# Overlapping the work between the two GCN layers with the tail of the first GCN aggregation, and a three-engine drain loop after it

A Trainium2 kernel in raw Bass, reviewed for correctness before it was run.

## The reference

~~~python
import numpy as np
import jax
import jax.numpy as jnp
def _softmax(x, axis=-1):
    return jax.nn.softmax(x, axis=axis)
def _gelu(x):
    return jax.nn.gelu(x, approximate=True)
def _silu(x):
    return jax.nn.silu(x)
def _sigmoid(x):
    return jax.nn.sigmoid(x)
def _layernorm(x, axis=-1, eps=1e-05):
    m = jnp.mean(x, axis=axis, keepdims=True)
    v = jnp.var(x, axis=axis, keepdims=True)
    return (x - m) / jnp.sqrt(v + eps)
def _scatter_add(tgt, idx, src, axis=0):
    return tgt.at[idx].add(src)
def _segment_sum(src, seg, n):
    return jax.ops.segment_sum(src, seg, n)
kernel_name = 'mk_gnn_preln_d2_gnn_r8_27dfb2'
def setup_inputs(seed: int=0):
    np.random.seed(seed)
    _w = jnp.asarray
    def _rec_inputs():
        import jax
        import jax.numpy as jnp
        _gk = jax.random.key(seed)
        x = -0.0002117 + 1 * jax.random.normal(jax.random.fold_in(_gk, 1), (6250, 512), jnp.float32)
        src = jax.random.randint(jax.random.fold_in(_gk, 2), (100000,), 0, 6250, jnp.int32)
        dst = jnp.minimum((6250 * jax.random.uniform(jax.random.fold_in(_gk, 3), (100000,)) ** 2.0).astype(jnp.int32), 49999)
        _o = jnp.argsort(dst, stable=True)
        src = src[_o]
        dst = dst[_o]
        return (x, src, dst)
    x, src, dst = _rec_inputs()
    def _L0_gnn_setup():
        import jax, jax.numpy as jnp
        import numpy as np
        N = 6250
        E = 50000
        IN_FEATS = 512
        HEADS = 8
        OUT_FEATS = 64
        NEG_SLOPE = 0.2
        key = jax.random.key(seed)
        ks = jax.random.split(key, 12)
        HF = HEADS * OUT_FEATS
        s = 1.0 / np.sqrt(IN_FEATS)
        inp = {'feat': jax.random.normal(ks[0], (N, IN_FEATS), dtype=jnp.float32), 'src': jax.random.randint(ks[1], (E,), 0, N, dtype=jnp.int32), 'dst': jax.random.randint(ks[2], (E,), 0, N, dtype=jnp.int32), 'W_src': jax.random.normal(ks[3], (IN_FEATS, HF), dtype=jnp.float32) * s, 'b_src': jax.random.normal(ks[4], (HF,), dtype=jnp.float32) * 0.01, 'W_dst': jax.random.normal(ks[5], (IN_FEATS, HF), dtype=jnp.float32) * s, 'b_dst': jax.random.normal(ks[6], (HF,), dtype=jnp.float32) * 0.01, 'W_val': jax.random.normal(ks[7], (IN_FEATS, HF), dtype=jnp.float32) * s, 'b_val': jax.random.normal(ks[8], (HF,), dtype=jnp.float32) * 0.01, 'attn_l': jax.random.normal(ks[9], (HEADS, OUT_FEATS), dtype=jnp.float32) * 0.1, 'attn_r': jax.random.normal(ks[10], (HEADS, OUT_FEATS), dtype=jnp.float32) * 0.1}
        return inp
    _L0_gnn_all = _L0_gnn_setup()
    _L0_gnn_in = {k: v for k, v in _L0_gnn_all.items() if k in ('W_src', 'b_src', 'W_dst', 'b_dst', 'W_val', 'b_val', 'attn_l', 'attn_r')}
    del _L0_gnn_all
    def _L1_gnn_setup():
        import jax, jax.numpy as jnp
        import numpy as np
        N_NODES = 6250
        N_EDGES = 50000
        D = 512
        SELF_LOOP_W = 2.0
        def _gcn_layer(x, W, b, src, dst, n_nodes):
            h = x @ W
            ones = jnp.ones(src.shape[0], dtype=h.dtype)
            deg = jax.ops.segment_sum(ones, dst, num_segments=n_nodes) + SELF_LOOP_W
            dinv = jnp.where(deg > 0, jax.lax.rsqrt(deg), 0.0)
            norm = dinv[src] * dinv[dst]
            msgs = h[src] * norm[:, None]
            agg = jax.ops.segment_sum(msgs, dst, num_segments=n_nodes)
            agg = agg + h * (SELF_LOOP_W * dinv * dinv)[:, None]
            return agg + b
        key = jax.random.key(seed)
        k0, k1, k2, k3 = jax.random.split(key, 4)
        t_rep = jax.random.normal(k0, (N_NODES, D), dtype=jnp.float32)
        edge_index = jax.random.randint(k1, (2, N_EDGES), 0, N_NODES, dtype=jnp.int64)
        W1 = jax.random.normal(k2, (D, D), dtype=jnp.float32) / np.sqrt(D).astype(np.float32)
        b1 = jnp.zeros((D,), jnp.float32)
        W2 = jax.random.normal(k3, (D, D), dtype=jnp.float32) / np.sqrt(D).astype(np.float32)
        b2 = jnp.zeros((D,), jnp.float32)
        return {'t_rep': t_rep, 'edge_index': edge_index, 'W1': W1, 'b1': b1, 'W2': W2, 'b2': b2}
    _L1_gnn_all = _L1_gnn_setup()
    _L1_gnn_in = {k: v for k, v in _L1_gnn_all.items() if k in ('W1', 'b1', 'W2', 'b2')}
    del _L1_gnn_all
    return {'x': x, 'src': src, 'dst': dst, 'L0_gnn_W_src': _L0_gnn_in['W_src'], 'L0_gnn_b_src': _L0_gnn_in['b_src'], 'L0_gnn_W_dst': _L0_gnn_in['W_dst'], 'L0_gnn_b_dst': _L0_gnn_in['b_dst'], 'L0_gnn_W_val': _L0_gnn_in['W_val'], 'L0_gnn_b_val': _L0_gnn_in['b_val'], 'L0_gnn_attn_l': _L0_gnn_in['attn_l'], 'L0_gnn_attn_r': _L0_gnn_in['attn_r'], 'L1_gnn_W1': _L1_gnn_in['W1'], 'L1_gnn_b1': _L1_gnn_in['b1'], 'L1_gnn_W2': _L1_gnn_in['W2'], 'L1_gnn_b2': _L1_gnn_in['b2']}
def reference(x, src, dst, L0_gnn_W_src, L0_gnn_b_src, L0_gnn_W_dst, L0_gnn_b_dst, L0_gnn_W_val, L0_gnn_b_val, L0_gnn_attn_l, L0_gnn_attn_r, L1_gnn_W1, L1_gnn_b1, L1_gnn_W2, L1_gnn_b2):
    import jax
    import jax.numpy as jnp
    def _L0_gnn_ref(feat, src, dst, W_src, b_src, W_dst, b_dst, W_val, b_val, attn_l, attn_r):
        import jax, jax.numpy as jnp
        import numpy as np
        N = 6250
        E = 50000
        IN_FEATS = 512
        HEADS = 8
        OUT_FEATS = 64
        NEG_SLOPE = 0.2
        feat_src = (feat @ W_src + b_src).reshape(N, HEADS, OUT_FEATS)
        feat_dst = (feat @ W_dst + b_dst).reshape(N, HEADS, OUT_FEATS)
        feat_v = (feat @ W_val + b_val).reshape(N, HEADS, OUT_FEATS)
        el = jnp.einsum('nhf,hf->nh', feat_src, attn_l)
        er = jnp.einsum('nhf,hf->nh', feat_dst, attn_r)
        e = el[src] + er[dst]
        e = jnp.where(e >= 0, e, NEG_SLOPE * e)
        e_max = jax.ops.segment_max(e, dst, num_segments=N)
        e_max = jnp.where(jnp.isfinite(e_max), e_max, 0.0)
        exp_e = jnp.exp(e - e_max[dst])
        denom = jax.ops.segment_sum(exp_e, dst, num_segments=N)
        a = exp_e / jnp.maximum(denom[dst], 1e-16)
        msg = feat_v[src] * a[:, :, None]
        rst = jax.ops.segment_sum(msg, dst, num_segments=N)
        return rst.reshape(N, HEADS * OUT_FEATS)
    def _L1_gnn_ref(t_rep, edge_index, W1, b1, W2, b2):
        import jax, jax.numpy as jnp
        import numpy as np
        N_NODES = 6250
        N_EDGES = 50000
        D = 512
        SELF_LOOP_W = 2.0
        def _gcn_layer(x, W, b, src, dst, n_nodes):
            h = x @ W
            ones = jnp.ones(src.shape[0], dtype=h.dtype)
            deg = jax.ops.segment_sum(ones, dst, num_segments=n_nodes) + SELF_LOOP_W
            dinv = jnp.where(deg > 0, jax.lax.rsqrt(deg), 0.0)
            norm = dinv[src] * dinv[dst]
            msgs = h[src] * norm[:, None]
            agg = jax.ops.segment_sum(msgs, dst, num_segments=n_nodes)
            agg = agg + h * (SELF_LOOP_W * dinv * dinv)[:, None]
            return agg + b
        src, dst = (edge_index[0], edge_index[1])
        x = _gcn_layer(t_rep, W1, b1, src, dst, N_NODES)
        x = jax.nn.relu(x)
        x = _gcn_layer(x, W2, b2, src, dst, N_NODES)
        x = jax.nn.relu(x)
        return x
    edge_index = jnp.stack([src, dst])
    h = jnp.maximum(_layernorm(x, axis=-1), 0.0)
    x = x + _L0_gnn_ref(h, src, dst, L0_gnn_W_src, L0_gnn_b_src, L0_gnn_W_dst, L0_gnn_b_dst, L0_gnn_W_val, L0_gnn_b_val, L0_gnn_attn_l, L0_gnn_attn_r)
    h = jnp.maximum(_layernorm(x, axis=-1), 0.0)
    x = x + _L1_gnn_ref(h, edge_index, L1_gnn_W1, L1_gnn_b1, L1_gnn_W2, L1_gnn_b2)
    return x
_drawn_inputs = setup_inputs
def setup_inputs(seed=0):
    import zlib
    import numpy as np
    out = dict(_drawn_inputs(seed))
    spreads = {'L1_gnn_b1': (0.0, 0.1), 'L1_gnn_b2': (0.0, 0.1)}
    factors = {'L0_gnn_b_src': 8.0,
     'L0_gnn_W_dst': 2.978,
     'L0_gnn_b_dst': 8.0,
     'L0_gnn_b_val': 6.481,
     'L0_gnn_attn_r': 2.827}
    for name, (base, spread) in spreads.items():
        noise = np.random.default_rng([zlib.crc32(name.encode()), seed]).standard_normal(out[name].shape)
        drawn = base * np.exp(spread * noise) if base else spread * noise
        out[name] = jnp.asarray(drawn.astype(out[name].dtype))
    for name, factor in factors.items():
        out[name] = (out[name] * factor).astype(out[name].dtype)
    return out
~~~

## The kernel before

This version passed the check below.

Parts that the change does not touch are left out, as marked.

~~~python
import numpy as np
import concourse.bass as bass
from concourse import mybir
from contextlib import ExitStack
F32 = mybir.dt.float32
BF16 = mybir.dt.bfloat16
F16 = mybir.dt.float16
I32 = mybir.dt.int32
ALU = mybir.AluOpType
ACT = mybir.ActivationFunctionType
AX = mybir.AxisListType
ds = bass.ds
P = 128
N, E, D, H = 6250, 100000, 512, 8
F = D // H
KC = D // P
TILES = -(-N // P)
NP = TILES * P
LAST = N - (TILES - 1) * P
J = -(-E // P)
EP = J * P
SLOTS = 8
BANKS = 4
AW = D + H
# ... lines 25 to 33 left out
CUT = Cut(2)
CHUNK_BLOCKS = -(-J // P)
UNITS = J // 2
RING = (6, 8)
SIXTH = -(-2 ** 16 // 6)
GE = CUT.edges
GROUPS = CUT.groups
SP = CUT.steps
XL = 8
OS = 8
EARLY_X1 = 20
LATE_X1 = 16
ENDS = 16
LAG = 2
OFFS = 8
WORD = 1023
MSGS = 3
PAIRS = 3
WB = 12
ROW = 391
ROWS = EP // ROW
SEEK = 7
GROUPED = (0, 8, 24, TILES)
XACT = 3
AHEAD = 8
GCOLS = 194
PCOLS = J - GCOLS
PB = -(-PCOLS // P)
Q = 4
ZW = 184
KT = 4
NA = -(-TILES // KT)
PICKS_RUN = 12
V1 = 9
V_AT = (V1 + 18, V1 + 25)
EXP_AT = (V1 + 31, V1 + 32)
W_AT = (V1 + 36, V1 + 37, V1 + 37, V1 + 38, V1 + 39, V1 + 39, TILES, TILES)
HT = 4
ER_LOAD = 104
RDEN = 8
XR = 4
SHORT = 3
BIG = 1e38
EPS = 1e-5
SLOPE = 0.2
class Step:
    def __init__(self, k, j, count, inner, turn=None):
        self.k, self.j, self.count, self.inner, self.turn = k, j, count, inner, turn
    def live(self, lag=0):
        return self.inner or 0 <= self.k - lag < self.count
    def past(self, n, lag=0):
        return self.inner or self.k - lag >= n
def pipelined(eng, count, unroll, lag, body, tail=0):
    lo = -(-(lag + unroll) // unroll) * unroll
    hi = lo + (count - tail - lo) // unroll * unroll
    for k in range(lo):
        body(Step(k, k % unroll, count, False, k // unroll))
    if hi > lo:
# ... lines 92 to 96 left out
def build(nc, x, src, dst, W_src, b_src, W_dst, b_dst, W_val, b_val, attn_l, attn_r, W1, b1, W2, b2, out):
    ctx = ExitStack()
    with ctx:
        def sb(name, shape, dt=F32):
            return ctx.enter_context(nc.sbuf_tensor(name, shape, dt))
        def ps(name, shape):
            return ctx.enter_context(nc.psum_tensor(name, shape, F32))
        def sem(name):
            return ctx.enter_context(nc.semaphore(name))
        def dram(name, shape, dt=F32):
            return nc.dram_tensor(name, shape, dt, kind="Internal").ap()
# ... lines 108 to 348 left out
        def _(dve):
# ... lines 350 to 546 left out
            def pick(s):
# ... lines 548 to 559 left out
                if s.live(2):
# ... lines 561 to 563 left out
                    dve.tensor_tensor(picked[:, par, :, :, :],
                                      sum_ps[(s.j - 2) % 4][:, 0:Q * NA * H].rearrange("p (q h a) -> p q h a", q=Q, h=H),
                                      a_hot[:, par, :, :].unsqueeze(2).to_broadcast([P, Q, H, NA]),
                                      ALU.mult).then_inc(el_masked, 1)
                if s.live(3):
                    g, par = s.k - 3, (s.j - 3) % 2
# ... lines 570 to 687 left out
            def aggregate_weighted(a):
                offs, need, slot = [None], [None], [None]
                def step(s):
                    if s.j % OFFS == 0:
                        if s.live():
# ... lines 693 to 700 left out
                    if s.live():
                        weights = w_ps[s.j // WB][:, s.j % WB, :].rearrange("p (c h) -> p c h", c=2)
                        if s.j % WB == 0:
                            dve.wait_ge(w_ps_set, s.turn * 2 + (s.j // WB + 1))
                        if s.j % 2 == 0:
                            dve.wait_ge(a["rows_ready"], need[0][s.j % OFFS // 2] & WORD)
                        got = rows_wmat[:, ds(slot[0][s.j % OFFS], 2 * AW)].rearrange("p (c n) -> p c n", c=2)
                        dve.tensor_tensor(msgs[:, s.j % MSGS, :, 0:D].rearrange("p c (h f) -> p c h f", f=F),
                                          got[:, :, 0:D].rearrange("p c (h f) -> p c h f", f=F),
                                          weights.unsqueeze(3).to_broadcast([P, 2, H, F]), ALU.mult).then_inc(msg_set, 1)
                    if s.live(LAG):
                        w, bank = s.k - LAG, (s.j - LAG) % PAIRS
                        dve.wait_ge(a["step_sum"], w + 1)
                        if s.past(1, LAG):
                            dve.wait_ge(a["acc_added"], 2 * w)
                        o = offs[0][s.j % OFFS]
                        for half, bank_ps in enumerate((sum_ps[bank], half_ps[bank])):
                            part = big[:, ds(o + half * (AW // 2), AW // 2)]
                            dve.tensor_tensor(part, part, bank_ps[:, 0:AW // 2], ALU.add).then_inc(a["acc_added"], 1)
                pipelined(dve, SP, 2 * WB, LAG, step)
            def aggregate(a):
                offs = [None]
                def step(s):
                    if s.j % OFFS == 0:
                        offs[0] = load_offs(s.k)
                    if s.live(LAG):
                        w, bank = s.k - LAG, (s.j - LAG) % BANKS
                        dve.wait_ge(a["step_sum"], w + 1)
                        if s.past(1, LAG):
                            dve.wait_ge(a["acc_added"], w)
                        o = offs[0][s.j % OFFS]
                        dve.tensor_tensor(big[:, ds(o, D)], big[:, ds(o, D)], sum_ps[bank][:, :], ALU.add).then_inc(a["acc_added"], 1)
                pipelined(dve, SP, OFFS, LAG, step)
            dve.wait_ge(tabs_in, 64)
            dve.wait_ge(big_zeroed, 1)
            aggregate_weighted(agg[0])
            def bank_out(m, s, lag):
                if s.live(lag):
                    t, par = s.k - lag, (s.j - lag) % 2
                    dve.wait_ge(m["turned"], t + 1)
                    if s.past(2, lag):
                        dve.wait_ge(m["summed"], t - 1)
                    dve.tensor_copy(rows[:, 4 + par, :], tr[par][:, :]).then_inc(m["hT_set"], 1)
            dve.wait_ge(bval_in, 16)
            dve.wait_ge(agg[0]["acc_added"], 2 * SP)
            den = big[:, :].rearrange("p (t n) -> p t n", n=AW)[:, :, D:AW]
            def invert(lo, hi, before):
                dve.tensor_scalar(rden[:, lo:hi, :], den[:, lo:hi, :], 1e-16, None, ALU.max).then_inc(rden_set, 1)
# ... lines 749 to 752 left out
            def begin_tile(s):
                t = s.k
                a_t = acc(t).rearrange("p (h f) -> p h f", f=F)
                dve.tensor_tensor(a_t, a_t, rden[:, t, :].unsqueeze(2).to_broadcast([P, H, F]),
                                  ALU.mult).then_inc(xr_scaled, 1)
                dve.wait_ge(xr_in[s.j], (t - s.j) * (16 // XR) + (16 + xr_before[s.j]))
                dve.scalar_tensor_tensor(xr_ring[:, s.j, :], bias[:, :], ind[:, ds(t, 1)], xr_ring[:, s.j, :],
                                         ALU.mult, ALU.add).then_inc(xb_set, 1)
            def tile_moments(t, par):
                wait_alone("dve", dve, x1_set, t + 1)
                dve.bn_stats(x1_stats[:, par, :], acc(t)).then_inc(x1_stat, 1)
                wait_alone("dve", dve, x1_stat, t + 1)
                dve.bn_aggr(mv[:, par, :], x1_stats[:, par, :]).then_inc(x1_var, 1)
            def tile_scale(t, par, reused):
                dve.wait_ge(x1_std, t + 1)
                if reused:
                    dve.wait_ge(mids[0]["h_set"], t - 1)
                dve.reciprocal(rstd[:, par:par + 1], std[:, par:par + 1]).then_inc(x1_rstd, 1)
                dve.wait_ge(x1_rstd, t + 1)
                dve.tensor_scalar(nmr[:, par:par + 1], mv[:, par, 0:1], rstd[:, par:par + 1], -1.0,
                                  ALU.mult, ALU.mult).then_inc(x1_nmr, 1)
            def residual(s):
                first_tiles = not s.inner and s.k < SHORT + 3
                if not s.inner and s.k == RDEN - 2:
                    invert(RDEN, TILES, 2)
                if s.live():
                    begin_tile(s)
                if s.live(1):
                    tile_moments(s.k - 1, (s.j - 1) % 2)
                if first_tiles and 1 <= s.k <= SHORT:
                    tile_scale(s.k - 1, (s.k - 1) % 2, s.k >= 3)
                if s.live(2) and not (first_tiles and s.k - 2 < SHORT):
                    tile_scale(s.k - 2, s.j % 2, s.past(2, 2))
                if first_tiles and 2 <= s.k < SHORT + 2:
                    bank_out(mids[0], s, 2)
                if not (first_tiles and s.k - 3 < SHORT):
                    bank_out(mids[0], s, 3)
            pipelined(dve, TILES, XR, 3, residual)
            dve.wait_ge(mids[0]["seeded"], TILES)
            aggregate(agg[1])
            dve.wait_ge(b_in[0], 16)
            dve.wait_ge(agg[1]["acc_added"], SP)
            def between(s):
                if s.live():
                    t = s.k
                    dve.scalar_tensor_tensor(acc(t), acc(t), dinv[:, ds(t, 1)], bias[:, :],
                                             ALU.mult, ALU.add).then_inc(mids[1]["y_set"], 1)
                bank_out(mids[1], s, 2)
                if s.live(4):
                    t = s.k - 4
                    dve.wait_ge(mids[1]["seeded"], t + 1)
                    dve.scalar_tensor_tensor(acc(t), b2_row, small[:, 6, ds(t, 1)], acc(t),
                                             ALU.mult, ALU.add).then_inc(b_added, 1)
            dve.wait_ge(b_in[1], 16)
            pipelined(dve, TILES, 2, 4, between)
            dve.wait_ge(b_added, TILES)
            aggregate(agg[2])
            def finish(t, x1):
                dve.wait_ge(relu_set, t + 1)
                dve.tensor_tensor(acc(t), acc(t), x1, ALU.add).then_inc(out_set, 1)
            dve.wait_ge(x1_early_in, 16 * EARLY_X1)
            for t in range(EARLY_X1):
                finish(t, x1_early(t))
            dve.wait_ge(x1_in[0], 16 * LATE_X1 + x1_before[0])
            for k in range(TILES - EARLY_X1):
                if k >= LATE_X1 and k % 2 == 0:
                    n = 1 + (k - LATE_X1) // 2
                    dve.wait_ge(x1_in[n], 16 * min(2, TILES - EARLY_X1 - k) + x1_before[n])
                finish(k + EARLY_X1, gcn_ring[:, late_slot(k), :])
        def load_x(eng, c):
            eng.dma_start(big[:, c * XL * D:(c + 1) * XL * D].rearrange("p (t d) -> p t d", d=D),
                          x[c * XL * P:(c + 1) * XL * P, :].rearrange("(t p) d -> p t d", p=P)).then_inc(x_in[c], 16)
        @block.sync
        def _(sp):
# ... lines 827 to 852 left out
            sp.dma_start(first(TILES - 1)[0:LAST, :], x[(TILES - 1) * P:N, :]).then_inc(x_in[TILES // XL], 16)
            sp.dma_start(bias[:, :], on_all(b_val)).then_inc(bval_in, 16)
            dst_flat = dst_line.rearrange("(p j) -> p j", j=J)
            for t in range(TILES):
                sp.wait_ge(hT_set, t + 1)
                sp.dma_start(ht_tab[t, :, :], ht_out(t % HT)).then_inc(ht_kept[t % HT], 16)
                if t in (8, 11):
# ... lines 860 to 866 left out
                if t == 30:
                    sp.wait_ge(folded, 10)
                    sp.dma_start(wmat[:, :, 0:D], W_val.rearrange("(k p) n -> p k n", p=P)).then_inc(wval_in, 16)
                if t == 36:
                    with nc.allow_non_contiguous_dma(reason="single dst at the borders of partitions"):
# ... lines 872 to 876 left out
            sp.dma_start(er_tab[0:EP, :].rearrange("(p j) h -> p (j h)", j=J).rearrange("p (r n) -> p r n", n=ZW),
                         zeros.unsqueeze(1).to_broadcast([P, J * H // ZW, ZW])).then_inc(er_zeroed, 16)
            sp.wait_ge(h_set, TILES)
            sp.wait_ge(dve_prep, marks["ends_of_units"])
            sp.dma_start(ends_tab, g_i[0]).then_inc(ends_kept, 16)
# ... lines 882 to 893 left out
            def load_tabs():
                sp.wait_ge(ends_kept, 16)
                sp.wait_ge(tabs_kept, 48)
                sp.dma_start(ends_row[:, 0:UNITS], ends_tab).then_inc(tabs_in, 16)
                for n in range(2):
                    sp.dma_start(slot_row[n], slot_tab[n].rearrange("b p -> (b p)")[0:SP].rearrange(
# ... lines 900 to 912 left out
            def refill(done, units):
# ... lines 914 to 916 left out
                for n in range(units):
                    sp.wait_ge(done, ends[n] & WORD if n < units - 1 else SP)
                    for c in range(2):
                        load_x1(2 * n + c)
# ... lines 921 to 944 left out
            sp.wait_ge(msg_set, SP)
            sp.wait_ge(agg[0]["onehot_set"], SP)
            def load_xr(t, slot):
                sp.dma_start(xr_ring[:, slot, :], x[ds(t * P, P), :]).then_inc(xr_in[slot], 16)
            for t in range(2):
                load_xr(t, t)
            sp.dma_start(wmat[:, :, 0:D], W1.rearrange("(k p) n -> p k n", p=P)).then_inc(mids[0]["w_in"], 16)
            for t in range(2, XR):
                load_xr(t, t)
            def keep_table(m, tab, s, lag):
                if s.live(lag):
                    t, par = s.k - lag, (s.j - lag) % 2
                    sp.wait_ge(m["tab_set"], t + 1)
                    sp.dma_start(tab[ds(t * P, P), :], rows[:, 6 + par, :]).then_inc(m["kept"][par], 16)
            def residual(s):
                if s.live(2):
                    t = s.k - 2
                    sp.wait_ge(x1_set, t + 1)
                    sp.dma_start(x1_tab[ds(t * P, P), :], acc(t)).then_inc(x1_kept[s.j % 2], 16)
                    ahead = t + XR
                    if s.inner or ahead < TILES - 1:
# ... lines 966 to 970 left out
            sp.wait_ge(xb_set, TILES)
            sp.dma_start(bias[:, :], on_all(b1)).then_inc(b_in[0], 16)
            sp.wait_ge(x1_set, TILES)
            sp.dma_start(b2_row, on_all(b2)).then_inc(b_in[1], 16)
            sp.wait_ge(mids[0]["summed"], TILES)
            sp.dma_start(wmat[:, :, 0:D], W2.rearrange("(k p) n -> p k n", p=P)).then_inc(mids[1]["w_in"], 16)
            all_kept(sp, x1_kept)
            count_rows(agg[1])
            sp.wait_ge(agg[1]["step_sum"], SP)
            for t in range(8):
                sp.dma_start(x1_early(t), x1_tab[t * P:(t + 1) * P, :]).then_inc(x1_early_in, 16)
            def between(s):
                keep_table(mids[1], h3_tab, s, 0)
            pipelined(sp, TILES, 2, 0, between)
            all_kept(sp, mids[1]["kept"])
            sp.wait_ge(b_added, TILES)
            for t in range(8, EARLY_X1):
                sp.dma_start(x1_early(t), x1_tab[t * P:(t + 1) * P, :]).then_inc(x1_early_in, 16)
# ... lines 989 to 998 left out
        def _(pool):
# ... lines 1000 to 1021 left out
            for s, w in enumerate((W_src_sb, W_dst_sb)):
                pool.tensor_tensor(bfold[:, s, :], bsd_sb[:, s, :], attn_sb[:, s, :], ALU.mult).then_inc(dve_setup, 1)
                pool.tensor_tensor(fold[:, s, :, :], w[:, :, :], attn_sb[:, s, :].unsqueeze(1).to_broadcast([P, KC, D]),
                                   ALU.mult).then_inc(dve_setup, 1)
            pool.wait_ge(edges_kept, 64)
            by_row = dst_rows.rearrange("g e -> (g e)").rearrange("(r e) -> r e", e=ROW)
            for g in range(TILES // SEEK):
                pool.wait_ge(dve_prep, marks[f"rows{g}"])
                if g >= 2:
                    pool.wait_ge(counted, SEEK * (g - 1))
                for t in range(g * SEEK, (g + 1) * SEEK):
                    pool.indirect_dma_start(seek_ring[:, t % (2 * SEEK), :], None, by_row, bass.IndirectOffsetOnAxis(
                        ap=er_idx[:, t:t + 1], axis=0)).then_inc(seek_in[g % 2], 16)
            pool.wait_ge(h_set, TILES)
            pool.iota(step_of, pattern=[[1, CUT.blocks * P]], base=0, channel_multiplier=0).then_inc(step_of_set, 1)
            def collect_dst():
# ... lines 1038 to 1067 left out
            for b in range(CUT.blocks):
                if b >= 2:
                    pool.wait_ge(w_turned, 4 * (b - 1))
                pool.indirect_dma_start(w_rows[:, b % 2, :], None, w_tab,
                                        bass.IndirectOffsetOnAxis(ap=gidx[:, b:b + 1], axis=0)).then_inc(w_in[b], 16)
            def gather(tab, a, ring, done):
                units, ends = a["units"], None
                for g in range(UNITS):
                    u, past = g % units, g - units
                    if past >= 0:
                        if past % ENDS == 0:
                            _, ends = nc.values_load_multi_w_load_instructions(
                                ends_row[:, past:min(past + ENDS, UNITS - units)], engines=(mybir.EngineType.Pool,),
                                min_val=1, max_val=SP, skip_runtime_bounds_check_because="clamped when the table is made")
                        wait_alone("pool", pool, done, ends[past % ENDS] & WORD)
                    for c in range(2):
                        n = 2 * g + c
# ... lines 1085 to 1091 left out
            def residual(s):
                if s.live():
                    t = s.k
                    wait_alone("pool", pool, xr_scaled, t + 1)
                    wait_alone("pool", pool, xb_set, t + 1)
                    pool.tensor_tensor(acc(t), acc(t), xr_ring[:, s.j, :], ALU.add).then_inc(x1_set, 1)
            pipelined(pool, TILES, XR, 0, residual)
            pool.wait_ge(x1_set, TILES)
# ... lines 1100 to 1104 left out
        def _(act):
# ... lines 1106 to 1109 left out
            def load_ht(t, slot):
                act.dma_start(ht_ring[:, slot, :], ht_tab[ds(t, 1), :, :].rearrange("a p n -> p (a n)")).then_inc(ht_in[slot], 16)
            def deviations(n, at):
                act.wait_ge(ln_set, 9 * n + 7)
                act.activation(ln[:, 3, at], ln[:, 1, at], ACT.Sqrt, bias=epsc[:, 0:1]).then_inc(std_set, 1)
                act.wait_ge(ln_set, 9 * n + 9)
            deviations(0, slice(GROUPED[0], GROUPED[1]))
            for k in range(TILES + 6):
# ... lines 1118 to 1120 left out
                if k < TILES:
# ... lines 1122 to 1124 left out
                    act.activation(rows[:, 2 + t % 2, :], first(t), ACT.Relu,
                                   bias=ln[:, 1, t:t + 1], scale=ln[:, 2, t:t + 1]).then_inc(h_set, 1)
                if 1 <= k <= TILES:
                    t = k - 1
                    act.wait_ge(h_turned, t + 1)
                    if t >= HT:
                        act.wait_ge(eler_sum, t - (HT - 1))
                        act.wait_ge(ht_kept[t % HT], t // HT * 16)
                    act.activation(ht_out(t % HT), tr[t % 2][:, :], ACT.Copy).then_inc(hT_set, 1)
                if k >= 6 and (k - 6) % 4 == 0:
                    q = (k - 6) // 4
                    n = min(4, TILES - 4 * q)
                    act.wait_ge(eler_sum, 4 * q + n)
                    if q >= 2:
                        act.wait_ge(eler_turned, q - 1)
                    act.activation(elerT[:, q % 2, 0:n * P], sm[q % 2][0:2 * H, 0:n * P], ACT.Copy).then_inc(elerT_set, 1)
            for n in range(HT):
                act.wait_ge(ht_kept[n], 16 * len(range(n, TILES, HT)))
            act.wait_ge(h_set, TILES)
            for n in range(HT):
                load_ht(n, n)
            def value(s):
                t, par = s.k, s.j % 2
                act.wait_ge(v_sum, t + 1)
                if s.past(2):
                    act.wait_ge(v_kept[par], slot_total(t - 2, par))
                act.activation(rows[:, par, :], sm[par][:, :], ACT.Copy).then_inc(v_set, 1)
                if s.inner or t + HT < TILES:
                    load_ht(t + HT, s.j)
                act.wait_ge(v_set, t + 1)
                act.dma_start(v_tab[ds(t * P, P), :], rows[:, par, :]).then_inc(v_kept[par], 16)
            pipelined(act, V1, HT, 0, value)
            act.wait_ge(dve_prep, marks["hist"])
            act.activation(small[:, 6, :], hist[:, :], ACT.Sqrt, bias=twoc[:, 0:1]).then_inc(std_set, 1)
            def far(s):
                g, par = s.k, s.j % 2
                act.wait_ge(low_in[s.j], (g - s.j) * 4 + (16 + low_before[s.j]))
                act.activation(src_far[:, par, :], low_all[:, s.j, :], ACT.Abs, bias=far_id[:, 0:1]).then_inc(far_dist, 1)
                act.wait_ge(far_dist, g + 1)
                if s.past(2):
                    act.wait_ge(el_summed, g - 1)
                act.activation(src_hot[:, par, KT - 1, :], src_far[:, par, :], ACT.Relu,
                               bias=ones[:, 0:1], scale=-1.0).then_inc(far_set, 1)
            pipelined(act, PCOLS // Q, 4, 0, far)
            def exponentials(half):
# ... lines 1170 to 1172 left out
            def place_odd(n):
# ... lines 1174 to 1179 left out
                act.activation(w_step[:, b * P:b * P + n_w, 4 * q:4 * q + 4],
                               tr[1][:, :].rearrange("p (q w) -> p w q", q=4)[:, 0:n_w, :], ACT.Copy).then_inc(w_placed_odd, 1)
            for t in range(V1, TILES + 1):
                for n in range(2):
                    if t == EXP_AT[n]:
                        exponentials(n)
                for n, at in enumerate(W_AT):
                    if t == at:
                        place_odd(n)
                if t < TILES:
                    value(Step(t, t % HT, TILES, False))
            def weights_out(n, b):
                at = ds(n * WB, WB) if isinstance(n, int) and n * WB + WB <= SP or not isinstance(n, int) else slice(n * WB, SP)
                n_w = WB if not isinstance(n, int) else min(WB, SP - n * WB)
                act.activation(w_ps[b][:, 0:n_w, :], w_step[:, at, :], ACT.Copy).then_inc(w_ps_set, 1)
            def make_onehots(a):
                def step(s):
                    n = s.k
                    if s.past(1):
                        act.wait_ge(a["onehot_set"], n)
                    for c in range(2):
                        act.activation(dist[:, c, :], iota[:, :], ACT.Abs,
                                       bias=ndrel[:, ds(n * 2 + c, 1)]).then_inc(a["dist_set"], 1)
                    act.wait_ge(a["dist_set"], 2 * n + 2)
                    if s.past(2):
                        act.wait_ge(a["step_sum"], n - 1)
                    if a["weighted"]:
                        act.activation(msgs[:, s.j % MSGS, :, D:AW], w_step[:, ds(n, 1), :].rearrange("p w (c h) -> p (w c) h", c=2),
                                       ACT.Copy)
                    act.activation(onehot[:, s.j % 2, :, :], dist[:, :, :], ACT.Relu,
                                   bias=ones[:, 0:1], scale=-1.0).then_inc(a["onehot_set"], 1)
                    if a["weighted"] and s.j % WB == 2:
                        half = s.j // WB
                        batch = s.turn * 2 + (half + 1)
                        if s.inner or batch * WB < SP:
                            weights_out(batch, (half + 1) % 2)
                if a["weighted"]:
                    pipelined(act, SP, 2 * WB, 0, step, tail=2 * WB)
                else:
                    pipelined(act, SP, 4, 0, step)
            all_placed(act)
            weights_out(0, 0)
            make_onehots(agg[0])
            def table_out(m, s, lag):
                if s.live(lag):
                    t, par = s.k - lag, (s.j - lag) % 2
                    act.wait_ge(m["summed"], t + 1)
                    if s.past(2, lag):
                        act.wait_ge(m["kept"][par], slot_total(t - 2, par))
                    act.activation(rows[:, 6 + par, :], mm[par][:, :], ACT.Copy).then_inc(m["tab_set"], 1)
                    if m is mids[0]:
                        act.wait_ge(x1_kept[par], slot_total(t, par))
                    act.activation(acc(t), mm[par][:, :], ACT.Copy, scale=2.0).then_inc(m["seeded"], 1)
            def normalized(t, par, reused):
                act.wait_ge(x1_nmr, t + 1)
                if reused:
                    act.wait_ge(mids[0]["turned"], t - 1)
                act.activation(rows[:, 2 + par, :], acc(t), ACT.Relu,
                               bias=nmr[:, par:par + 1], scale=rstd[:, par:par + 1]).then_inc(mids[0]["h_set"], 1)
            def residual(s):
                first_tiles = not s.inner and s.k < SHORT + 2
                if s.live(1):
                    t, par = s.k - 1, (s.j - 1) % 2
                    act.wait_ge(x1_var, t + 1)
                    act.activation(std[:, par:par + 1], mv[:, par, 1:2], ACT.Sqrt,
                                   bias=eps_deg[:, ds(t, 1)], scale=deg[:, ds(t, 1)]).then_inc(x1_std, 1)
                if first_tiles and 1 <= s.k <= SHORT:
                    normalized(s.k - 1, (s.k - 1) % 2, s.k >= 3)
                if s.live(2) and not (first_tiles and s.k - 2 < SHORT):
                    normalized(s.k - 2, s.j % 2, s.past(2, 2))
                table_out(mids[0], s, 4)
            pipelined(act, TILES, 2, 4, residual)
            make_onehots(agg[1])
            def between(s):
                if s.live(1):
                    t, par = s.k - 1, (s.j - 1) % 2
                    act.wait_ge(mids[1]["y_set"], t + 1)
                    if s.past(2, 1):
                        act.wait_ge(mids[1]["turned"], t - 1)
                    act.activation(rows[:, 2 + par, :], acc(t), ACT.Relu,
                                   scale=dinv[:, ds(t, 1)]).then_inc(mids[1]["h_set"], 1)
                table_out(mids[1], s, 3)
            pipelined(act, TILES, 2, 3, between)
            make_onehots(agg[2])
            act.wait_ge(agg[2]["acc_added"], SP)
            def finish(s):
                act.activation(acc(s.k), acc(s.k), ACT.Relu, scale=dinv[:, ds(s.k, 1)]).then_inc(relu_set, 1)
            pipelined(act, TILES, 7, 0, finish)
        @block.tensor
        def _(pe):
            pe.wait_ge(ident_set, 2)
            pe.wait_ge(dve_prep, marks["lasts"])
            pe.matmul(hist_ps[:, 0:ROWS - 1], ones[0:1, :], lasts, start=True, stop=True).then_inc(pe_prep, 1)
            def turn(bank, slot, done):
                for k in range(KC):
                    last = nc.tensor.transpose(bank[:, k * P:(k + 1) * P], rows[:, slot, k * P:(k + 1) * P], ident[:, :])
                last.then_inc(done, 1)
            def product(bank, slot, rhs, done):
# ... lines 1278 to 1280 left out
            for k in range(TILES + 8):
                if k < TILES:
                    t = k
                    pe.wait_ge(h_set, t + 1)
                    if t >= 2:
                        pe.wait_ge(hT_set, t - 1)
                    turn(tr[t % 2], 2 + t % 2, h_turned)
                if 1 <= k <= TILES:
                    t = k - 1
                    q, n = divmod(t, 4)
                    if t == 0:
                        pe.wait_ge(folded, 10)
                    pe.wait_ge(hT_set, t + 1)
                    if n == 0 and q >= 2:
                        pe.wait_ge(elerT_set, q - 1)
# ... lines 1296 to 1324 left out
            pe.matmul(misc[:, 0:TILES], shift[:, :], small[:, 1, :], start=True, stop=True)
            pe.matmul(misc[:, P:P + TILES - 1], last_hot[:, :], small[0:1, 1, 1:TILES], start=True, stop=True).then_inc(pe_prep, 1)
            values(1)
            pe.wait_ge(dve_prep, marks["low"])
# ... lines 1329 to 1380 left out
            def turn_weights(n):
                b, lo = divmod(n, 2)
                if lo == 0:
                    pe.wait_ge(w_in[b], 16)
                halves = w_rows[:, b % 2, :].rearrange("p (c e h) -> p c h e", c=2, h=H)
                for q in (2 * lo, 2 * lo + 1):
# ... lines 1387 to 1393 left out
            for n in range(2):
# ... lines 1395 to 1400 left out
                lo = n
                pe.transpose(misc[:, 2 * P:2 * P + H], carry_row[:, 2, lo:lo + P], ident[0:H, 0:H]).then_inc(pe_prep, 1)
            for n, at in enumerate(W_AT):
                values(at - values_done[0])
                turn_weights(n)
            def aggregate_weighted(a):
                def step(s):
                    w, bank = s.k, s.j % PAIRS
                    pe.wait_ge(a["onehot_set"], w + 1)
                    pe.wait_ge(msg_set, w + 1)
                    if s.past(PAIRS):
                        pe.wait_ge(a["acc_added"], 2 * (w - PAIRS + 1))
                    for n in range(2):
                        for bank_ps, lo, hi in ((sum_ps[bank], 0, AW // 2), (half_ps[bank], AW // 2, AW)):
                            last = pe.matmul(bank_ps[:, 0:hi - lo], onehot[:, s.j % 2, n, :], msgs[:, s.j % MSGS, n, lo:hi],
                                             start=(n == 0), stop=(n == 1))
                    last.then_inc(a["step_sum"], 1)
                pipelined(pe, SP, 4 * PAIRS, 0, step)
            def aggregate(a):
                need, slot = [None], [None]
                def step(s):
                    w, bank = s.k, s.j % BANKS
                    if s.j == 0:
                        _, need[0] = nc.values_load_multi_w_load_instructions(
                            need_row[:, ds(s.turn * (OFFS // 2), OFFS // 2)], engines=(mybir.EngineType.PE,),
                            min_val=1, max_val=UNITS, skip_runtime_bounds_check_because="clamped when the table is made")
                        _, slot[0] = nc.values_load_multi_w_load_instructions(
                            slot_row[1][:, ds(w, OFFS)], engines=(mybir.EngineType.PE,), min_val=0,
                            max_val=(RING[1] - 1) * 2 * D, skip_runtime_bounds_check_because="masked when the table is made")
                    if s.j % 2 == 0:
                        pe.wait_ge(a["rows_ready"], need[0][s.j // 2] & WORD)
                    pe.wait_ge(a["onehot_set"], w + 1)
                    if s.past(BANKS):
                        pe.wait_ge(a["acc_added"], w - BANKS + 1)
                    for n in range(2):
                        last = pe.matmul(sum_ps[bank][:, :], onehot[:, s.j % 2, n, :], edge[:, ds(slot[0][s.j] + n * D, D)],
                                         start=(n == 0), stop=(n == 1))
                    last.then_inc(a["step_sum"], 1)
                pipelined(pe, SP, OFFS, 0, step)
            all_placed(pe)
            pe.wait_ge(v_set, TILES)
            aggregate_weighted(agg[0])
            def dense_layer(m, lag):
                pe.wait_ge(m["w_in"], 16)
                def step(s):
                    if s.live(lag):
                        t, par = s.k - lag, (s.j - lag) % 2
                        pe.wait_ge(m["h_set"], t + 1)
                        if s.past(2, lag):
                            pe.wait_ge(m["hT_set"], t - 1)
                        turn(tr[par], 2 + par, m["turned"])
                    if s.live(lag + 1):
                        t, par = s.k - lag - 1, (s.j - lag - 1) % 2
                        pe.wait_ge(m["hT_set"], t + 1)
                        if s.past(2, lag + 1):
                            pe.wait_ge(m["seeded"], t - 1)
                        product(mm[par][:, :], 4 + par, lambda k: wmat[:, k, 0:D], m["summed"])
                pipelined(pe, TILES, 2, lag + 1, step)
            dense_layer(mids[0], 0)
            pe.wait_ge(tabs_in, 64)
            aggregate(agg[1])
            dense_layer(mids[1], 0)
            aggregate(agg[2])
_INS = ["x", "src", "dst", "L0_gnn_W_src", "L0_gnn_b_src", "L0_gnn_W_dst", "L0_gnn_b_dst", "L0_gnn_W_val", "L0_gnn_b_val",
        "L0_gnn_attn_l", "L0_gnn_attn_r", "L1_gnn_W1", "L1_gnn_b1", "L1_gnn_W2", "L1_gnn_b2"]
def kernel(**inputs):
    import concourse.bacc as bacc
    from concourse.bass_utils import run_bass_kernel_spmd as run
    nc = bacc.Bacc("TRN2", target_bir_lowering=False, num_devices=1)
    arrays, args = {}, []
    for name in _INS:
        a = np.ascontiguousarray(inputs[name])
        arrays[name] = a
        args.append(nc.dram_tensor(name, a.shape, mybir.dt.from_np(a.dtype), kind="ExternalInput").ap())
    out = nc.dram_tensor("out", [N, D], F32, kind="ExternalOutput").ap()
    build(nc, *args, out)
    return run(nc, [arrays], core_ids=[0]).results[0]["out"]
~~~

## The change

Edges are sorted by destination, so after step `UNITS + t` of the first GCN aggregation node tile `t` receives no more sums. The change uses this to apply bias, ReLU and transpose to settled tiles inside the last steps of that aggregation, staggered by `LAG`, `H_LAG`, `TURN_LAG` and `BACK_LAG`, on PSUM banks the aggregation does not use. The transposed tile goes back into `acc(t)`. A short loop after the aggregation then multiplies by `W2`, writes the table, seeds the accumulators and adds the second bias.

~~~diff
--- before.py
+++ after.py
@@ -45,8 +45,9 @@
 LATE_X1 = 16
 ENDS = 16
 LAG = 2
 OFFS = 8
+H_LAG, TURN_LAG, BACK_LAG = 7, 9, 12
 WORD = 1023
 MSGS = 3
 PAIRS = 3
 WB = 12
@@ -72,8 +73,9 @@
 ER_LOAD = 104
 RDEN = 8
 XR = 4
 SHORT = 3
+SETTLED = UNITS
 BIG = 1e38
 EPS = 1e-5
 SLOPE = 0.2
 class Step:
@@ -717,9 +719,9 @@
                         for half, bank_ps in enumerate((sum_ps[bank], half_ps[bank])):
                             part = big[:, ds(o + half * (AW // 2), AW // 2)]
                             dve.tensor_tensor(part, part, bank_ps[:, 0:AW // 2], ALU.add).then_inc(a["acc_added"], 1)
                 pipelined(dve, SP, 2 * WB, LAG, step)
-            def aggregate(a):
+            def aggregate(a, settled):
                 offs = [None]
                 def step(s):
                     if s.j % OFFS == 0:
                         offs[0] = load_offs(s.k)
@@ -729,9 +731,11 @@
                         if s.past(1, LAG):
                             dve.wait_ge(a["acc_added"], w)
                         o = offs[0][s.j % OFFS]
                         dve.tensor_tensor(big[:, ds(o, D)], big[:, ds(o, D)], sum_ps[bank][:, :], ALU.add).then_inc(a["acc_added"], 1)
-                pipelined(dve, SP, OFFS, LAG, step)
+                    if settled and not s.inner and s.k < SP:
+                        settled(s.k)
+                pipelined(dve, SP, OFFS, LAG, step, tail=(SP - SETTLED) * bool(settled))
             dve.wait_ge(tabs_in, 64)
             dve.wait_ge(big_zeroed, 1)
             aggregate_weighted(agg[0])
             def bank_out(m, s, lag):
@@ -788,26 +792,31 @@
                 if not (first_tiles and s.k - 3 < SHORT):
                     bank_out(mids[0], s, 3)
             pipelined(dve, TILES, XR, 3, residual)
             dve.wait_ge(mids[0]["seeded"], TILES)
-            aggregate(agg[1])
-            dve.wait_ge(b_in[0], 16)
+            def biased(t):
+                if t == 0:
+                    dve.wait_ge(b_in[0], 16)
+                dve.scalar_tensor_tensor(acc(t), acc(t), dinv[:, t:t + 1], bias[:, :], ALU.mult, ALU.add).then_inc(mids[1]["y_set"], 1)
+            def turned_back(t):
+                dve.wait_ge(mids[1]["turned"], t + 1)
+                dve.tensor_copy(acc(t), sm[t % 2][:, :]).then_inc(mids[1]["hT_set"], 1)
+            def between(k):
+                if 0 <= k - LAG - SETTLED < TILES:
+                    biased(k - LAG - SETTLED)
+                if 0 <= k - BACK_LAG - SETTLED < TILES:
+                    turned_back(k - BACK_LAG - SETTLED)
+            aggregate(agg[1], between)
             dve.wait_ge(agg[1]["acc_added"], SP)
-            def between(s):
-                if s.live():
-                    t = s.k
-                    dve.scalar_tensor_tensor(acc(t), acc(t), dinv[:, ds(t, 1)], bias[:, :],
-                                             ALU.mult, ALU.add).then_inc(mids[1]["y_set"], 1)
-                bank_out(mids[1], s, 2)
-                if s.live(4):
-                    t = s.k - 4
+            dve.wait_ge(b_in[1], 16)
+            for k in range(SP, SP + TILES + 1):
+                between(k)
+                t = k - SP - 1
+                if t >= 0:
                     dve.wait_ge(mids[1]["seeded"], t + 1)
-                    dve.scalar_tensor_tensor(acc(t), b2_row, small[:, 6, ds(t, 1)], acc(t),
-                                             ALU.mult, ALU.add).then_inc(b_added, 1)
-            dve.wait_ge(b_in[1], 16)
-            pipelined(dve, TILES, 2, 4, between)
+                    dve.scalar_tensor_tensor(acc(t), b2_row, small[:, 6, t:t + 1], acc(t), ALU.mult, ALU.add).then_inc(b_added, 1)
             dve.wait_ge(b_added, TILES)
-            aggregate(agg[2])
+            aggregate(agg[2], None)
             def finish(t, x1):
                 dve.wait_ge(relu_set, t + 1)
                 dve.tensor_tensor(acc(t), acc(t), x1, ALU.add).then_inc(out_set, 1)
             dve.wait_ge(x1_early_in, 16 * EARLY_X1)
@@ -1191,9 +1200,9 @@
             def weights_out(n, b):
                 at = ds(n * WB, WB) if isinstance(n, int) and n * WB + WB <= SP or not isinstance(n, int) else slice(n * WB, SP)
                 n_w = WB if not isinstance(n, int) else min(WB, SP - n * WB)
                 act.activation(w_ps[b][:, 0:n_w, :], w_step[:, at, :], ACT.Copy).then_inc(w_ps_set, 1)
-            def make_onehots(a):
+            def make_onehots(a, settled=None):
                 def step(s):
                     n = s.k
                     if s.past(1):
                         act.wait_ge(a["onehot_set"], n)
@@ -1212,12 +1221,14 @@
                         half = s.j // WB
                         batch = s.turn * 2 + (half + 1)
                         if s.inner or batch * WB < SP:
                             weights_out(batch, (half + 1) % 2)
+                    if settled and not s.inner:
+                        settled(n)
                 if a["weighted"]:
                     pipelined(act, SP, 2 * WB, 0, step, tail=2 * WB)
                 else:
-                    pipelined(act, SP, 4, 0, step)
+                    pipelined(act, SP, 4, 0, step, tail=(SP - SETTLED) * bool(settled))
             all_placed(act)
             weights_out(0, 0)
             make_onehots(agg[0])
             def table_out(m, s, lag):
@@ -1225,12 +1236,13 @@
                     t, par = s.k - lag, (s.j - lag) % 2
                     act.wait_ge(m["summed"], t + 1)
                     if s.past(2, lag):
                         act.wait_ge(m["kept"][par], slot_total(t - 2, par))
-                    act.activation(rows[:, 6 + par, :], mm[par][:, :], ACT.Copy).then_inc(m["tab_set"], 1)
+                    got = (mm if m is mids[0] else (hist_ps, misc))[par]
+                    act.activation(rows[:, 6 + par, :], got[:, :], ACT.Copy).then_inc(m["tab_set"], 1)
                     if m is mids[0]:
                         act.wait_ge(x1_kept[par], slot_total(t, par))
-                    act.activation(acc(t), mm[par][:, :], ACT.Copy, scale=2.0).then_inc(m["seeded"], 1)
+                    act.activation(acc(t), got[:, :], ACT.Copy, scale=2.0).then_inc(m["seeded"], 1)
             def normalized(t, par, reused):
                 act.wait_ge(x1_nmr, t + 1)
                 if reused:
                     act.wait_ge(mids[0]["turned"], t - 1)
@@ -1248,19 +1260,21 @@
                 if s.live(2) and not (first_tiles and s.k - 2 < SHORT):
                     normalized(s.k - 2, s.j % 2, s.past(2, 2))
                 table_out(mids[0], s, 4)
             pipelined(act, TILES, 2, 4, residual)
-            make_onehots(agg[1])
-            def between(s):
-                if s.live(1):
-                    t, par = s.k - 1, (s.j - 1) % 2
-                    act.wait_ge(mids[1]["y_set"], t + 1)
-                    if s.past(2, 1):
-                        act.wait_ge(mids[1]["turned"], t - 1)
-                    act.activation(rows[:, 2 + par, :], acc(t), ACT.Relu,
-                                   scale=dinv[:, ds(t, 1)]).then_inc(mids[1]["h_set"], 1)
-                table_out(mids[1], s, 3)
-            pipelined(act, TILES, 2, 3, between)
+            def rectified(t):
+                act.wait_ge(mids[1]["y_set"], t + 1)
+                if t >= 2:
+                    act.wait_ge(mids[1]["turned"], t - 1)
+                act.activation(rows[:, 2 + t % 2, :], acc(t), ACT.Relu, scale=dinv[:, t:t + 1]).then_inc(mids[1]["h_set"], 1)
+            def between(k):
+                if 0 <= k - H_LAG - SETTLED < TILES:
+                    rectified(k - H_LAG - SETTLED)
+            make_onehots(agg[1], between)
+            for k in range(SP, SP + TILES + 1):
+                between(k)
+                if k > SP:
+                    table_out(mids[1], Step(k - SP - 1, (k - SP - 1) % 2, TILES, False), 0)
             make_onehots(agg[2])
             act.wait_ge(agg[2]["acc_added"], SP)
             def finish(s):
                 act.activation(acc(s.k), acc(s.k), ACT.Relu, scale=dinv[:, ds(s.k, 1)]).then_inc(relu_set, 1)
@@ -1415,9 +1429,9 @@
                             last = pe.matmul(bank_ps[:, 0:hi - lo], onehot[:, s.j % 2, n, :], msgs[:, s.j % MSGS, n, lo:hi],
                                              start=(n == 0), stop=(n == 1))
                     last.then_inc(a["step_sum"], 1)
                 pipelined(pe, SP, 4 * PAIRS, 0, step)
-            def aggregate(a):
+            def aggregate(a, settled=None):
                 need, slot = [None], [None]
                 def step(s):
                     w, bank = s.k, s.j % BANKS
                     if s.j == 0:
@@ -1435,9 +1449,11 @@
                     for n in range(2):
                         last = pe.matmul(sum_ps[bank][:, :], onehot[:, s.j % 2, n, :], edge[:, ds(slot[0][s.j] + n * D, D)],
                                          start=(n == 0), stop=(n == 1))
                     last.then_inc(a["step_sum"], 1)
-                pipelined(pe, SP, OFFS, 0, step)
+                    if settled and not s.inner:
+                        settled(s.k)
+                pipelined(pe, SP, OFFS, 0, step, tail=(SP - SETTLED) * bool(settled))
             all_placed(pe)
             pe.wait_ge(v_set, TILES)
             aggregate_weighted(agg[0])
             def dense_layer(m, lag):
@@ -1457,10 +1473,26 @@
                         product(mm[par][:, :], 4 + par, lambda k: wmat[:, k, 0:D], m["summed"])
                 pipelined(pe, TILES, 2, lag + 1, step)
             dense_layer(mids[0], 0)
             pe.wait_ge(tabs_in, 64)
-            aggregate(agg[1])
-            dense_layer(mids[1], 0)
+            def between(k):
+                t = k - TURN_LAG - SETTLED
+                if 0 <= t < TILES:
+                    pe.wait_ge(mids[1]["h_set"], t + 1)
+                    if t >= 2:
+                        pe.wait_ge(mids[1]["hT_set"], t - 1)
+                    turn(sm[t % 2], 2 + t % 2, mids[1]["turned"])
+            aggregate(agg[1], between)
+            pe.wait_ge(mids[1]["w_in"], 16)
+            for t in range(TILES):
+                between(SP + t)
+                pe.wait_ge(mids[1]["hT_set"], t + 1)
+                if t >= 2:
+                    pe.wait_ge(mids[1]["seeded"], t - 1)
+                for k in range(KC):
+                    last = pe.matmul((hist_ps, misc)[t % 2][:, :], acc(t)[:, k * P:(k + 1) * P], wmat[:, k, 0:D],
+                                     start=(k == 0), stop=(k == KC - 1))
+                last.then_inc(mids[1]["summed"], 1)
             aggregate(agg[2])
 _INS = ["x", "src", "dst", "L0_gnn_W_src", "L0_gnn_b_src", "L0_gnn_W_dst", "L0_gnn_b_dst", "L0_gnn_W_val", "L0_gnn_b_val",
         "L0_gnn_attn_l", "L0_gnn_attn_r", "L1_gnn_W1", "L1_gnn_b1", "L1_gnn_W2", "L1_gnn_b2"]
 def kernel(**inputs):
~~~

## The check

The check is the build for the chip, then a run in the instruction-level simulator with its race detector on. The run must end, and the outputs must be finite and agree with the reference within bounds. The ways it can end:

A. it passes
B. a data race: two accesses to the same memory (SBUF, PSUM or DRAM) that nothing orders, a PSUM bank conflict among them
C. a semaphore race: a wait that different increments can meet, or an increment or clear that is not ordered with a wait and can change what the wait sees
D. deadlock or hang: instructions wait on each other for ever, whether the build finds the cycle, the simulator stops, or the run times out
E. NaN or inf turns up in an output or on the way
F. wrong values: finite, but they differ from the reference by more than the check allows
G. a read of memory that was never written or still holds another tile's data, or an access out of bounds
H. the build refuses the kernel: no space, an operand or instruction that the hardware rules do not allow, or a check of the builder such as low-precision accumulation
I. the chip stops the program with an error

## The review, before the run

Constants: `J` = 782, `UNITS` = `SETTLED` = 391, `TILES` = 49. `CUT.steps` is not shown. A walk over 391 units and 49 tiles needs 439 steps, and 439 is used below; 440 gives the same result.

**Settled claim.** Each new step advances the unit, the tile or both, so at step w the tile is at least w - 390. `biased(t)` runs at DVE k = t + 393, after the add of step t + 391, which touches tile t + 1 or later. The wait `dve.wait_ge(a["acc_added"], w)` before that add covers every earlier add into `acc(t)`. Safe, if padding steps do not point back at an early tile.

**Loop bounds.** With the new `tail`, the rolled loops stop at 384 (DVE, PE) and 388 (ACT). The first uses are k = 393, 400 and 398, all in unrolled steps. DVE skips `settled` for k >= SP and the later loop starts at SP, so no tile is lost or done twice.

**Buffers.**
- `acc(t)`: biased, read by ACT, overwritten by `turned_back`, read by PE, then overwritten by the seed. These are chained by `y_set`, `h_set`, `turned`, `hT_set` and `summed`. Safe.
- `rows` slots 2 and 3: `rectified(t)` waits `turned >= t-1`. Safe.
- `sm`: `turn` waits `hT_set >= t-1`. Safe.
- `hist_ps` and `misc`: the matmul waits `seeded >= t-1`. Safe. Their declarations are not shown and they must be 512 columns wide. `sm` must also be disjoint from `sum_ps`; the earlier code, which appears to use the two together, suggests it is.

**Waits inside the aggregation.** ACT at k waits for `turn(k-400)`, which PE issues at its own k after step k. The one-hot for that step is already set. PE at k waits for `turned_back(k-402)`, which DVE issues at k+1. DVE at k+1 needs only PE step k-1. There is no cycle here.

**Waits in the drain loops.** This is the place that deserves the least trust, because each engine now also waits on the second half of the layer:
- ACT at k runs `between(k)` first and only then `table_out` for tile k-SP-1, which increments `seeded`.
- DVE at k runs `between(k)` and then `dve.wait_ge(mids[1]["seeded"], t + 1)` with t = k-SP-1.
- PE at k runs `between(k)` and then the product of tile k-SP.

Stepping through with SP = 439:
- DVE k = 439 does `turned_back(36)`. DVE k = 440 does `turned_back(37)`, so `hT_set` = 38. DVE then waits `seeded >= 1`.
- PE at 439 does `turn(39)`, which needs `hT_set >= 38` and gets it, so `turned` = 40. It multiplies tile 0, so `summed` = 1. At 440 it wants `turn(40)`, which needs `hT_set >= 39`. That is `turned_back(38)`, at DVE k = 38 + 12 + 391 = 441.
- ACT at 439 does `rectified(41)`, which needs `turned >= 40` and gets it. At 440 it wants `rectified(42)`, which needs `turned >= 41`, that is `turn(40)`. `table_out` of tile 0, the only producer of `seeded` = 1, stands after it in the same iteration.

ACT therefore waits for PE's `turn(40)`. PE waits for DVE's `turned_back(38)`. DVE waits for ACT's seed of tile 0. Each queue runs in order and no other instruction increments these semaphores, so the ring closes.

The offsets from SP cancel, so 440 steps close the same ring one tile later. Only SP of 446 or more would have the last `rectified` (k = 446) finished before `table_out` starts, and nothing shown pads SP that far: `min(WB, SP - n * WB)` handles an unrounded count.

**Other waits.** `w_in` (W2) and `b_in[1]` depend only on the residual phase. The gather depends on `step_sum`. None of them can release the ring.

**Numerics.** The arithmetic and its order per element are unchanged. The second product reads fp32 transposes from `acc(t)` in place of `rows`.

Chances: A 3%, B 3%, C 1%, D 89%, E 0.5%, F 1%, G 0.5%, H 1.5%, I 0.5%.

Forecast: D

## The result

The version deadlocked.

~~~text
DeadlockException: Deadlock detected!
simulate(): machine quiescent with 44 timeline(s) still parked — deadlock:
  core 0 I-18864: parked on SemWait { wait: SyncWait { sync_type: semaphore, id: 237, ant_name: Some("gcn2_kept0"), wait_mode: sem_ge_imm, wait_value: Some(400), wait_reg: None }, receive_overhead_ns: 8 }
  core 0 I-26131: parked on SemWait { wait: SyncWait { sync_type: semaphore, id: 232, ant_name: Some("gcn2_turned"), wait_mode: sem_ge_imm, wait_value: Some(42), wait_reg: None }, receive_overhead_ns: 8 }
  core 0 I-26133: parked on DeviceAcquire { device: Engine { engine: Activation, component: WAIT_STAGE }, role: OTHER, parts: DeviceParts { mask: 65535, mode: 0 } }
  core 0 I-26134: parked on DeviceAcquire { device: Engine { engine: Activation, component: WAIT_STAGE }, role: OTHER, parts: DeviceParts { mask: 65535, mode: 0 } }
  core 0 I-26136: parked on DeviceAcquire { device: Engine { engine: Activation, component: WAIT_STAGE }, role: OTHER, parts: DeviceParts { mask: 65535, mode: 0 } }
  core 0 I-30253: parked on DeviceAcquire { device: Engine { engine: PE, component: WAIT_STAGE }, role: OTHER, parts: DeviceParts { mask: 65535, mode: 0 } }
  core 0 I-30253: parked on SemWait { wait: SyncWait { sync_type: semaphore, id: 233, ant_name: Some("gcn2_hT_set"), wait_mode: sem_ge_imm, wait_value: Some(40), wait_reg: None }, receive_overhead_ns: 29 }
  core 0 I-30254: parked on DeviceAcquire { device: Engine { engine: PE, component: WAIT_STAGE }, role: OTHER, parts: DeviceParts { mask: 65535, mode: 0 } }
  core 0 I-30255: parked on DeviceAcquire { device: Engine { engine: PE, component: WAIT_STAGE }, role: OTHER, parts: DeviceParts { mask: 65535, mode: 0 } }
  core 0 I-30256: parked on DeviceAcquire { device: Engine { engine: PE, component: WAIT_STAGE }, role: OTHER, parts: DeviceParts { mask: 65535, mode: 0 } }
  core 0 I-30258: parked on DeviceAcquire { device: Engine { engine: PE, component: WAIT_STAGE }, role: OTHER, parts: DeviceParts { mask: 65535, mode: 0 } }
  core 0 I-30259: parked on DeviceAcquire { device: Engine { engine: PE, component: WAIT_STAGE }, role: OTHER, parts: DeviceParts { mask: 65535, mode: 0 } }
  core 0 I-30260: parked on DeviceAcquire { device: Engine { engine: PE, component: WAIT_STAGE }, role: OTHER, parts: DeviceParts { mask: 65535, mode: 0 } }
  core 0 I-30261: parked on DeviceAcquire { device: Engine { engine: PE, component: WAIT_STAGE }, role: OTHER, parts: DeviceParts { mask: 65535, mode: 0 } }
[cut]
~~~

## The repair

A later version passed the same check. Against the failing version:

~~~diff
--- before.py
+++ after.py
@@ -802,21 +802,21 @@
                 dve.tensor_copy(acc(t), sm[t % 2][:, :]).then_inc(mids[1]["hT_set"], 1)
             def between(k):
                 if 0 <= k - LAG - SETTLED < TILES:
                     biased(k - LAG - SETTLED)
                 if 0 <= k - BACK_LAG - SETTLED < TILES:
                     turned_back(k - BACK_LAG - SETTLED)
             aggregate(agg[1], between)
             dve.wait_ge(agg[1]["acc_added"], SP)
             dve.wait_ge(b_in[1], 16)
-            for k in range(SP, SP + TILES + 1):
+            for k in range(SP, SP + TILES + 3):
                 between(k)
-                t = k - SP - 1
+                t = k - SP - 3
                 if t >= 0:
                     dve.wait_ge(mids[1]["seeded"], t + 1)
                     dve.scalar_tensor_tensor(acc(t), b2_row, small[:, 6, t:t + 1], acc(t), ALU.mult, ALU.add).then_inc(b_added, 1)
             dve.wait_ge(b_added, TILES)
             aggregate(agg[2], None)
             def finish(t, x1):
                 dve.wait_ge(relu_set, t + 1)
                 dve.tensor_tensor(acc(t), acc(t), x1, ALU.add).then_inc(out_set, 1)
             dve.wait_ge(x1_early_in, 16 * EARLY_X1)
~~~

## Why

**The fault.** After the aggregation three engines run drain loops. While late tiles remain, a trip first serves a late tile in `between` and then, apart from the first trip on ACT and DVE, an early tile of the second half. The tiles are coupled by trip order. The Vector engine (DVE) waits for the seed one trip too early.

The message fixes the missing step count. `rectified(t)` waits for `turned` >= t-1, so the parked wait for 42 is `rectified(43)`. It is on ACT, because the next numbered instructions queue on the Activation wait stage. It runs at k = 43 + 7 + 391 = 441. `turn(t)` waits for `hT_set` >= t-1, so the PE's wait for 40 is `turn(41)`, at k = 41 + 9 + 391 = 441. The PE's other wait on `hT_set`, `t + 1` = 40 before the product of tile 39, would come after all turns, when 42 is long met. Both parked trips are SP + 1 if SP = 440.

**Code order with SP = 440.**
- ACT, k = 441: `between(k)` is `rectified(43)`. Then comes `table_out` of tile 0. It holds the only increment that takes `mids[1]["seeded"]` to 1.
- PE, second trip: `between(SP + t)` is `turn(41)`. It is the increment that takes `turned` to 42. It stands after `turn(40)` and the product of tile 0.
- DVE, k = 441: `between(k)` is `biased(48)` and then `turned_back(38)`, which makes `hT_set` 39. Then comes `dve.wait_ge(mids[1]["seeded"], t + 1)` with t = 0. `turned_back(39)`, which would make 40, stands in trip 442, after that wait.

**Who waits for whom.** DVE at `seeded` >= 1 waits for ACT's `table_out` of tile 0. ACT, ahead of it, waits at `turned` >= 42 for the PE's `turn(41)`. The PE waits at `hT_set` >= 40 for `turned_back(39)`, which DVE holds behind its own wait. Nothing else increments these semaphores, so the ring never opens.

The `WAIT_STAGE` lines, apart from that of I-30253, which is the PE's parked wait itself, are instructions queued behind these waits. `gcn2_kept0` >= 400 is 16 × 25, the count for all even tiles of the table. It is downstream, since no table row is stored before `table_out`.

**The repair.** `t = k - SP - 3` removes the fault. DVE now waits for `seeded` >= 1 only in trip 443, after `turned_back(39)` in 442 and `turned_back(40)` in 443. `turn(41)` can run, then `rectified(43)`, then the seed.

For a general tile t:
- As long as `rectified(43 + t)` stands ahead of it (t up to 5), ACT's `table_out(t)` needs `turn(41 + t)`.
- That needs `turned_back(39 + t)`, in DVE trip 442 + t. The DVE wait before it asks only for `seeded` >= t - 1.
- The product of tile t on the PE, which precedes `turn(41 + t)`, also asks for no more than `seeded` >= t - 1.

Every such dependency points to an earlier seed. This cures the cycle and does not merely hide it.

`range(SP, SP + TILES + 3)` is the other half of the repair. With the old bound t would end at 46 and `b_added` at 47, so `dve.wait_ge(b_added, TILES)` would hang. By the same count an offset of 2 would also break the ring (not run).

The stages inside the aggregation, the `tail` arguments and the moves to `sm`, `hist_ps` and `misc` are unchanged in the repaired version, which passed. None of them had to change, though the lags of those stages set which tiles meet in one trip.

**Not settled.** The visible part of the list has no line for the Vector engine, so its place is counted from code. The value of SP is inferred. The engine parked on `gcn2_kept0` is not named.

## On a chip

Yes. The ring lies in the program's own semaphore waits and each engine's order, so the kernel would hang until the execution timeout. This rests on the code and on the Trainium skill, "Debugging Trainium Hangs", which names an unsatisfiable set of semaphore waits as a cause of kernel hangs; no chip run is shown.

## The review in hindsight

The review was right in letter and cause. The deciding step was to stop checking each buffer by itself and walk the three drain loops trip by trip with numbers: "`table_out` of tile 0, the only producer of `seeded` = 1, stands after it in the same iteration." It then named the whole ring: ACT on the PE's turn, the PE on DVE's `turned_back`, DVE on ACT's seed.

It worked with 439 steps and got waits of 41 and 39. The message shows 42 and 40, which is its "440 gives the same result" case, one tile later. Noticing that the offsets from `SP` cancel is what made the forecast safe without the missing value.

Its bound also holds. At `SP` = 446 the last `rectified` falls in a trip before the first `table_out`, and its turn depends on a `turned_back` that DVE does before its first seed wait.

Its separate finding that the waits inside the aggregation form no cycle fits the repair, which leaves that part alone and passes.

## What to carry to other kernels

When a stage is moved ahead of the rest of its pipeline, an in-order engine can serve two distant tiles in one trip, and a wait for one tile can hold up the other tile's producer. For every engine write down, per trip, which tile each wait and each increment belongs to, then follow one full ring of waits with numbers. Waits that are correct for each buffer alone do not show that the loops can advance together. When the lag of a late stage is raised, extend the loop bound by the same amount, so that the final count is still reached.
